# A change to a kernel

A Trainium2 kernel in raw Bass. Each change is traced through the code before it is run; then its result is given, and at the end why.

## The inputs

From the reference program:

~~~python
kernel_name = 'mk_gnn_ffn_d1_gnn_r64_172ed7'
~~~

The reference program's inputs, by name, type and shape:

~~~text
x: float32 [128, 768]
src: int32 [4096]
dst: int32 [4096]
L0_gnn_W1: float32 [768, 6144]
L0_gnn_a_src1: float32 [8, 768]
L0_gnn_a_dst1: float32 [8, 768]
L0_gnn_b1: float32 [6144]
L0_gnn_W2: float32 [6144, 768]
L0_gnn_a_src2: float32 [1, 768]
L0_gnn_a_dst2: float32 [1, 768]
L0_gnn_b2: float32 [768]
L0_ffn_Wg: float32 [768, 8]
L0_ffn_bg: float32 [8]
L0_ffn_W1: float32 [8, 768, 3072]
L0_ffn_b1: float32 [8, 3072]
L0_ffn_W2: float32 [8, 3072, 768]
L0_ffn_b2: float32 [8, 768]
L0_ffn_Wv: float32 [768]
L0_ffn_bv: float32 []
L0_ffn_Wm: float32 [768]
L0_ffn_bm: float32 []
L0_ffn_Wo: float32 [2, 768]
L0_ffn_bo: float32 [768]
L0_ffn_bk_scale: float32 []
~~~

## The kernel

This version passes the check below. Parts that the changes do not touch are left out, as marked.

~~~python
import concourse.bass as bass
from concourse import mybir
from contextlib import ExitStack
P = 128
N = 128
D = 768
HEADS = 8
EDGES = 4096
EXPERTS = 8
HID = 3072
KT = D // P
HB = D // 2
QU = HID // D
CAP = 64
ROUNDS = EXPERTS
SLOTS = 8
GRAINS = 4
KEEP = 12
# ... lines 19 to 21 left out
NEG = -1e30
FAR = 1e18
CL = 8
CH = N // CL
BACK = 32
# ... lines 27 to 32 stand in the diff
def gnn_moe_kernel(nc, x, src, dst, gw1, gas1, gad1, gb1, gw2, gas2, gad2, gb2,
                   wg, bg, w1, b1, w2, b2, wv, bv, wm, bm, wo, bo, bks, out):
    f32, f32r, bf16, i32 = mybir.dt.float32, mybir.dt.float32r, mybir.dt.bfloat16, mybir.dt.int32
    ALU, ACT = mybir.AluOpType, mybir.ActivationFunctionType
    AX = mybir.AxisListType.X
    V, S, G, T = nc.vector, nc.scalar, nc.gpsimd, nc.tensor
    ctx = ExitStack()
    with ctx:
        ctx.enter_context(nc.allow_non_contiguous_dma(reason="the gate's columns, 768 words each"))
        def sem(name):
            return ctx.enter_context(nc.semaphore(name))
# ... lines 44 to 51 left out
        def place(name, shape, dt=f32):
            t = nc.alloc_sbuf_tensor_at(name, shape, dt, offset=top[0])
            top[0] += size(shape, dt)
            return t
        def region(tenants):
            first, end, got = top[0], top[0], []
# ... lines 58 to 88 left out
        x_sb = place("x_sb", [P, D])
# ... lines 90 to 99 left out
        counts = place("counts", [P, P])
        mask_bias = place("mask_bias", [P, P])
# ... lines 102 to 105 left out
        ident = place("ident", [P, P])
        ident_b = place("ident_b", [P, P], bf16)
        later = place("later", [P, P])
        slot_no = place("slot_no", [P, 2, CAP])
        fold = place("fold", [P, CAP])
        ones = place("ones", [P, P])
        edges_i = place("edges_i", [P, 2, EDGES // P], i32)
        edges_f = place("edges_f", [P, 2, EDGES // P])
        gb1_rows = place("gb1_rows", [HEADS * KT, P])
        gb1_T = place("gb1_T", [P, HEADS * KT])
        b1_rows = place("b1_rows", [96, 2, P])
        b1_T = place("b1_T", [P, EXPERTS + 1, QU * KT])
        b1_over = place("b1_over", [P, EXPERTS, QU * KT])
        b2_sb = place("b2_sb", [EXPERTS, D])
        gate_w = place("gate_w", [P, KT, EXPERTS + 1])
        gate_b = place("gate_b", [P, EXPERTS + 1])
# ... lines 122 to 124 left out
        alpha = place("alpha", [P, 2, HEADS])
        alpha2 = place("alpha2", [P, 2, 1])
        small = place("small", [P, 64])
# ... lines 128 to 135 stand in the diff
        route_f = place("route_f", [P, 2])
        route = place("route", [P, 2], i32)
        score_row = place("score_row", [1, 2, P])
        top16 = place("top16", [1, 16])
        keep = place("keep", [P, 1])
# ... lines 141 to 156 left out
        ps = ctx.enter_context(nc.psum_tensor("ps", [P, 8, 512], f32))
        def col(i, n=1):
            return small[:, i:i + n]
        SUM, MEAN, VAR, RSTD, MX, SS, RS = 0, 1, 2, 3, 4, 12, 20
        TOPP, NEGZ, SCORE, THR, VCOL, SMAX, IDX = 28, 29, 30, 31, 32, 33, 34
        raw_in = [sem(f"raw_in{i}") for i in range(SLOTS)]
        used = sem("used")
        x_in, edges_in, small_in = sem("x_in"), sem("edges_in"), sem("small_in")
        row_in = sem("row_in")
        spread = sem("spread")
        iota_done, pool_ones = sem("iota_done"), sem("pool_ones")
        dve_step = sem("dve_step")
        consts = sem("consts")
        var_ready, rstd_ready = sem("var_ready"), sem("rstd_ready")
        xn_ready, xT_done, xT_ready = sem("xn_ready"), sem("xT_done"), sem("xT_ready")
        hot_ready, hot_used = sem("hot_ready"), sem("hot_used")
        bias_done, bias_ready = sem("bias_done"), sem("bias_ready")
        h_ready = sem("h_ready")
        alpha_used = sem("alpha_used")
        att_scores, att_shift, att_exp = sem("att_scores"), sem("att_shift"), sem("att_exp")
        att_prob, att_turned, att_ready = sem("att_prob"), sem("att_turned"), sem("att_ready")
        agg_done, elu_in, elu_exp, elu_ready = sem("agg_done"), sem("elu_in"), sem("elu_exp"), sem("elu_ready")
# ... lines 179 to 184 stand in the diff
        hi_ready, lo_ready, lo_pool = sem("hi_ready"), sem("lo_ready"), sem("lo_pool")
        upper_ready = sem("upper_ready")
        turned, biased_ready, gelu_done, hidden_ready = (sem("turned"), sem("biased_ready"),
                                                         sem("gelu_done"), sem("hidden_ready"))
        y_ready, scattered, ffn_added = sem("y_ready"), sem("scattered"), sem("ffn_added")
        place_ready, place_turned, place_T_ready = (sem("place_ready"), sem("place_turned"),
                                                    sem("place_T_ready"))
        gather_done, gathered_ready = sem("gather_done"), sem("gathered_ready")
        v_ready, v_turned = sem("v_ready"), sem("v_turned")
        cf_init, cf_ready, cf_moved = sem("cf_init"), sem("cf_ready"), sem("cf_moved")
        final_ready, out_done = sem("final_ready"), sem("out_done")
        def used_in(r, pos):
            return GRAINS * (2 * HEADS + 2 * QU * r + pos)
# ... lines 198 to 201 left out
        def _(sp):
            def gnn_half(n):
                unit, half = n // 2, n % 2
                if unit < HEADS:
                    rows_ = gw1[half * 3 * P:(half + 1) * 3 * P, unit * D:(unit + 1) * D]
                else:
# ... lines 208 to 213 stand in the diff
                sp.dma_start(raw[:, n % SLOTS, :, :], gnn_half(n)).then_inc(raw_in[n % SLOTS], 16)
            def load_round(r, e):
                for i in range(ROUND_HALVES):
                    kind, q = UNITS[i // 2]
                    half = i % 2
                    if kind == "up":
                        view = w1[e, half * 3 * P:(half + 1) * 3 * P, q * D:(q + 1) * D]
                    else:
                        view = w2[e, q * D + half * 3 * P:q * D + (half + 1) * 3 * P, :]
                    sp.wait_ge(used, 2 * (GNN_HALVES + ROUND_HALVES * r + i - SLOTS + 1))
# ... lines 224 to 227 left out
            sp.wait_ge(route_ready, 1)
            rounds = sp.value_load(route[0:1, 0:1], min_val=ROUNDS, max_val=ROUNDS + 1)
# ... lines 230 to 233 left out
            sp.wait_ge(final_ready, 1)
            sp.dma_start(out, xc[:, :]).then_inc(out_done, 16)
            sp.wait_ge(out_done, 16)
        @block.gpsimd
        def _(pool):
# ... lines 239 to 250 left out
            G.tensor_tensor(col(RSTD), col(VAR), half_pow[:, :], ALU.pow).then_inc(rstd_ready, 1)
            for i in range(len(pairs)):
# ... lines 253 to 258 left out
                else:
                    target = targets[i - HEADS]
                    if target is wo_rows:
                        pool.wait_ge(alpha_used, HEADS)
# ... lines 263 to 270 left out
            G.tensor_tensor(col(RSTD), col(VAR), half_pow[:, :], ALU.pow).then_inc(rstd_ready, 1)
# ... lines 272 to 276 left out
            for at in range(2):
                for row, sign in ((0, 1.0), (1, 1.0), (2, -1.0), (3, -1.0)):
                    first = 4 * row + 2 * at + row % 2
# ... lines 280 to 282 left out
            def round_(r):
                for pos in range(2 * QU):
                    slot = (2 * pos + 1) % SLOTS
                    pool.wait_ge(hi_ready, GRAINS * (2 * QU * r + pos) + 4)
                    G.tensor_tensor(wlo[:, 3, :, :], raw[:, slot, :, HB:D], whi[:, 3, :, :].bitcast(f32),
                                    ALU.subtract).then_inc(lo_pool, 1)
            pool.wait_ge(route_ready, 1)
            rounds = pool.value_load(route[0:1, 0:1], min_val=ROUNDS, max_val=ROUNDS + 1)
            with pool.Fori(0, rounds) as r:
# ... lines 292 to 298 stand in the diff
                    (gb1_rows[:, :], gb1.rearrange("(j p) -> j p", p=P)),
                    (b1_rows[:, 0, :], b1[0:4, :].rearrange("e (j p) -> (e j) p", p=P)),
                    (b1_rows[:, 1, :], b1[4:8, :].rearrange("e (j p) -> (e j) p", p=P)),
                    (b2_sb[:, :], b2),
                    (gate_w[:, :, 0:EXPERTS], wg.rearrange("(k p) e -> p k e", p=P)),
                    (gate_w[:, :, EXPERTS:EXPERTS + 1], wm.rearrange("(k p) e -> p k e", p=P)),
                    (gate_b[:, 0:EXPERTS], bg.to_broadcast([P, EXPERTS])),
                    (gate_b[:, EXPERTS:EXPERTS + 1], bm.to_broadcast([P, 1])),
# ... lines 307 to 316 stand in the diff
                S.copy(blocks(h_sb[:, h, :]), ps[:, b:b + 2, 0:HB]).then_inc(h_ready, 1)
            def exponents(a, n):
                act.wait_ge(att_shift, a + 1)
                S.activation(att_p[:, 0:n, :], att_e[:, 0:n, :], ACT.Exp).then_inc(att_exp, 1)
# ... lines 321 to 328 stand in the diff
            for k in range(4):
                elu_exponent(k)
            take_head(7)
            for k in range(4, 8):
                elu_exponent(k)
            exponents(1, GROUP)
            for k in range(8, 16):
                elu_exponent(k)
            act.wait_ge(used, GRAINS * 2 * HEADS)
            S.copy(blocks(h2_sb[:, :]), ps[:, 0:2, 0:HB]).then_inc(h2_ready, 1)
            exponents(2, 1)
            act.wait_ge(gate_in, 1)
            S.activation(prob[:, :], prob[:, :], ACT.Exp)
# ... lines 342 to 348 stand in the diff
                        half, b = j // 2, j % 2
                        slot = (2 * pos + half) % SLOTS
                        if b == 0:
                            act.wait_ge(raw_in[slot], 16 * (GNN_HALVES // SLOTS + 2 * r + (2 * pos + half) // SLOTS + 1))
                        act.wait_ge(used, used_in(r, pos - 1) + j + 1)
                        S.copy(whi[:, j, :, :], raw[:, slot, :, b * HB:(b + 1) * HB]).then_inc(hi_ready, 1)
                def take_upper(q):
                    act.wait_ge(used, used_in(r, UNITS.index(("up", q)) + 1))
                    b = 2 * (q % 2)
                    S.copy(blocks(upper[:, q % 2, :]), ps[:, b:b + 2, 0:HB]).then_inc(upper_ready, 1)
                def gelu(q):
                    act.wait_ge(biased_ready, QU * r + q + 1)
                    S.activation(active[:, :, :], biased[:, :, :], ACT.Gelu_apprx_tanh).then_inc(gelu_done, 1)
                for pos, (kind, q) in enumerate(UNITS):
# ... lines 363 to 385 stand in the diff
            def step(ins):
                steps[0] += 1
                ins.then_inc(dve_step, 1)
                dve.wait_ge(dve_step, steps[0])
            dve.wait_ge(iota_done, 2)
# ... lines 391 to 396 stand in the diff
            V.tensor_scalar(e8[:, :], free_f[:, 0:EXPERTS], -float(EXPERTS), None, ALU.add)
            V.tensor_copy(slot_no[:, 0, :], free_f[:, 0:CAP])
            V.tensor_copy(slot_no[:, 1, :], free_f[:, 0:CAP])
            step(V.tensor_scalar(ident[:, :], free_f[:, :], part_f[:, :], None, ALU.is_equal))
            V.tensor_tensor(fold[:, :], ident[:, 0:CAP], ident[:, CAP:2 * CAP], ALU.add).then_inc(consts, 1)
            def normalise(source, i):
                step(V.tensor_scalar(col(MEAN), col(SUM), 1.0 / D, None, ALU.mult))
# ... lines 404 to 406 left out
                V.tensor_scalar(col(VAR), col(SS), 1.0 / D, EPS, ALU.mult, ALU.add).then_inc(var_ready, 1)
                dve.wait_ge(rstd_ready, i)
                V.tensor_scalar(xn[:, :], xc[:, :], col(RSTD), None, ALU.mult).then_inc(xn_ready, 1)
            def take_xT(i):
                dve.wait_ge(xT_done, i)
                V.tensor_copy(xT[:, :, :].rearrange("p (b k) t -> p b (k t)", b=2),
                              ps[:, 5:7, 0:HB]).then_inc(xT_ready, 1)
            dve.wait_ge(x_in, 16)
            step(V.reduce_sum(col(SUM), x_sb[:, :], AX))
            normalise(x_sb, 1)
# ... lines 417 to 423 stand in the diff
                    last = V.tensor_tensor(target[:, :, :], free_f[:, :].unsqueeze(1).to_broadcast([P, 8, P]),
# ... lines 425 to 433 stand in the diff
                for j in range(2):
                    dot = V.tensor_tensor_reduce(out=xc[:, :], in0=h_sb[:, h, :], in1=att_rows[:, h % 2, j, :],
                                                 scale=1.0, scalar=0.0, op0=ALU.mult, op1=ALU.add,
                                                 accum_out=alpha[:, j, h:h + 1])
                    if j == 0:
                        step(dot)
                dot.then_inc(alpha_used, 1)
                dve.wait_ge(alpha_used, h + 1)
            def attention(a, n, dst_alpha, turned_at):
                R = ps[:, 4, 0:n * P].rearrange("p (h s) -> p h s", h=n)
                shape = [P, n, P]
                e, p = att_e[:, 0:n, :], att_p[:, 0:n, :]
                dve.wait_ge(att_scores, a + 1)
                step(V.tensor_tensor(p, R, dst_alpha.unsqueeze(2).to_broadcast(shape), ALU.add))
                step(V.scalar_tensor_tensor(out=e, in0=p, scalar=0.2, in1=p, op0=ALU.mult, op1=ALU.max))
                step(V.tensor_tensor(e, e, mask_bias[:, :].unsqueeze(1).to_broadcast(shape), ALU.add))
                step(V.reduce_max(col(MX, n), e, AX))
                V.tensor_tensor(e, e, col(MX, n).unsqueeze(2).to_broadcast(shape), ALU.subtract).then_inc(att_shift, 1)
                dve.wait_ge(att_exp, a + 1)
                step(V.tensor_tensor(p, p, counts[:, :].unsqueeze(1).to_broadcast(shape), ALU.mult))
                step(V.reduce_sum(col(SS, n), p, AX))
                step(V.reciprocal(col(RS, n), col(SS, n)))
                V.tensor_tensor(p, p, col(RS, n).unsqueeze(2).to_broadcast(shape), ALU.mult).then_inc(att_prob, 1)
                dve.wait_ge(att_turned, a + 1)
                V.tensor_copy(att_T[:, 0:n, :].rearrange("p h s -> p (h s)"), turned_at).then_inc(att_ready, 1)
            def elu(k):
# ... lines 460 to 462 left out
                if k >= 2:
                    dve.wait_ge(elu_ready, k - 1)
                step(V.tensor_tensor(y, ps[:, 5 + k % 2, 0:HB].rearrange("p (j t) -> p j t", j=3),
                                     gb1_T[:, 3 * k:3 * k + 3].unsqueeze(2).to_broadcast(shape), ALU.add))
                V.tensor_scalar(e, y, 0.0, None, ALU.min).then_inc(elu_in, 1)
                step(V.tensor_scalar(y, y, 0.0, None, ALU.max))
                if k % 8:
                    elu_out(k - 1)
            def elu_out(k):
# ... lines 472 to 477 stand in the diff
            V.tensor_scalar(wide_i[:, 0, :], free_i[:, :], 3, None, ALU.logical_shift_right)
            V.tensor_scalar(wide_i[:, 1, :], free_i[:, :], 5, None, ALU.logical_shift_right)
            V.memset(to_forward[:, :], 0.0)
# ... lines 481 to 486 left out
            V.tensor_scalar(step_mask[:, :], free_f[:, 0:CL], shifted[:, 1:2], None, ALU.is_equal)
            V.tensor_scalar(own_chunk[:, :], free_f[0:CP, 0:CH], shifted[0:CP, 2:3], CHUNK_SCALE,
                            ALU.is_equal, ALU.mult)
            V.tensor_scalar(direction[:, 0:1], part_f[0:CP, :], float(CH), None, ALU.is_lt)
            V.tensor_scalar(direction[:, 1:2], part_f[0:CP, :], float(BACK), None, ALU.is_ge)
            V.tensor_scalar(to_chunks[:, :], wide[0:2, 1, 0:CP], part_f[0:2, :], None, ALU.is_equal)
# ... lines 493 to 502 stand in the diff
            for k in range(4):
                elu(k)
            head_alpha(7)
# ... lines 506 to 508 left out
            dve.wait_ge(spread, HEADS + 2)
# ... lines 510 to 515 left out
            dve.wait_ge(spread, HEADS + 1)
# ... lines 517 to 523 left out
            dve.wait_ge(alpha_used, HEADS + 1)
# ... lines 525 to 533 left out
            V.tensor_scalar(prob[:, :], logit[:, 0:EXPERTS], col(SMAX), None, ALU.subtract).then_inc(gate_in, 1)
            dve.wait_ge(gate_exp, 1)
            step(V.reduce_sum(col(SS), prob[:, :], AX))
            step(V.reciprocal(col(RS), col(SS)))
            step(V.tensor_scalar(prob[:, :], prob[:, :], col(RS), None, ALU.mult))
            step(V.reduce_max(col(TOPP), prob[:, :], AX))
# ... lines 540 to 549 stand in the diff
                            None, ALU.is_equal).then_inc(place_ready, 1)
            V.reduce_sum(route_f[:, 0:1], over[:, :], AX)
            step(V.tensor_tensor_reduce(out=best8[:, :], in0=over[:, :], in1=free_f[:, 0:EXPERTS], scale=1.0,
# ... lines 553 to 557 left out
            step(V.tensor_scalar(rank[:, 8:9], rank[:, 8:9], -float(CAP), None, ALU.add))
            V.memset(ffn[:, :], 0.0).then_inc(ffn_added, 1)
            def take_gathered(r_done, bank):
                dve.wait_ge(gather_done, r_done)
                view = ps[:, bank, 0:HB].rearrange("p (k j) -> p k j", k=KT)
                V.tensor_copy(gathered[:, :, 0:CAP], view).then_inc(gathered_ready, 1)
# ... lines 564 to 587 stand in the diff
                dve.wait_ge(scattered, n)
                dve.wait_ge(ffn_added, n)
                V.tensor_tensor(blocks(ffn[:, :]), ps[:, 4:6, 0:HB], blocks(ffn[:, :]),
                                ALU.add).then_inc(ffn_added, 1)
            def round_(r):
                unit0 = 2 * QU * r
                def split_low(pos, grains):
                    for j in grains:
                        half, b = j // 2, j % 2
                        slot = (2 * pos + half) % SLOTS
                        dve.wait_ge(hi_ready, GRAINS * (unit0 + pos) + j + 1)
                        V.tensor_tensor(wlo[:, j, :, :], raw[:, slot, :, b * HB:(b + 1) * HB],
                                        whi[:, j, :, :].bitcast(f32), ALU.subtract).then_inc(lo_ready, 1)
                def add_bias(q):
                    dve.wait_ge(turned, QU * r + q + 1)
# ... lines 603 to 606 left out
                def split_hidden(q):
                    dve.wait_ge(gelu_done, QU * r + q + 1)
                    V.tensor_copy(hidden[:, q % 2, :, 0:CAP], active[:, :, :]).then_inc(hidden_ready, 1)
                    dve.wait_ge(hidden_ready, 2 * (QU * r + q) + 1)
                    V.tensor_tensor(hidden[:, q % 2, :, CAP:P], active[:, :, :],
# ... lines 612 to 620 stand in the diff
                    else:
                        split_low(pos, range(1))
                        add_bias(q)
                        split_low(pos, range(1, 2))
                        split_hidden(q)
                        split_low(pos, range(2, 3))
# ... lines 627 to 629 left out
            rounds = dve.value_load(route[0:1, 0:1], min_val=ROUNDS, max_val=ROUNDS + 1)
            with dve.Fori(0, rounds) as r:
                round_(r)
            dve.wait_ge(scattered, rounds + 1)
            dve.wait_ge(ffn_added, rounds + 1)
            step(V.tensor_tensor(blocks(ffn[:, :]), ps[:, 4:6, 0:HB], blocks(ffn[:, :]), ALU.add))
            dve.wait_ge(spread, HEADS + 4)
# ... lines 637 to 641 left out
            V.tensor_scalar(v_steps[:, :], step_mask[:, :], col(VCOL), None, ALU.mult).then_inc(v_ready, 1)
# ... lines 643 to 702 left out
        def _(pe):
            def turn_x(i):
                pe.wait_ge(xn_ready, i)
                for k in range(KT):
                    last = T.transpose(ps[:, 5 + k // 3, (k % 3) * P:(k % 3 + 1) * P], xn[:, k * P:(k + 1) * P],
                                       ident[:, :])
# ... lines 709 to 734 stand in the diff
                        for b in range(2):
                            last = T.matmul(ps[:, 2 * (h % 2) + b, 0:HB], xT[:, 3 * half + k, :],
                                            raw[:, n % SLOTS, k, b * HB:(b + 1) * HB],
                                            start=(n % 2 == 0 and k == 0), stop=(n % 2 == 1 and k == 2))
                    last.then_inc(used, 2)
            def scores(a, n, source):
                if a:
                    pe.wait_ge(att_ready, a)
                for h in range(n):
                    last = T.matmul(ps[:, 4, h * P:(h + 1) * P], source(h).to_broadcast([P, P]), ident[:, :],
                                    start=True, stop=True)
                last.then_inc(att_scores, 1)
            def turn_weights(a, n, first):
                pe.wait_ge(att_prob, a + 1)
                for h in range(n):
                    last = T.transpose(ps[:, 4, first + h * P:first + (h + 1) * P], att_p[:, h, :], ident[:, :])
                last.then_inc(att_turned, 1)
            def aggregate(k):
                h = k // 2
                pe.wait_ge(att_ready, h // GROUP + 1)
                if k >= 2:
                    pe.wait_ge(elu_in, k - 1)
                for j in range(3):
                    c = (3 * (k % 2) + j) * P
# ... lines 759 to 767 stand in the diff
                        for b in range(2):
                            last = T.matmul(ps[:, b, 0:HB], eluT[:, KT * h + 3 * half + k, :],
                                            raw[:, n % SLOTS, k, b * HB:(b + 1) * HB],
# ... lines 771 to 802 stand in the diff
            turn_weights(2, 1, P)
            pe.wait_ge(att_ready, 3)
            pe.wait_ge(h2_ready, 1)
            for b in range(2):
                last = T.matmul(ps[:, 2 + b, 0:HB], att_T[:, 0, :], h2_sb[:, b * HB:(b + 1) * HB],
                                start=True, stop=True)
            last.then_inc(out2_done, 1)
            turn_x(2)
            pe.wait_ge(xT_ready, 2)
            for k in range(KT):
                last = T.matmul(ps[:, 7, 0:EXPERTS + 1], xT[:, k, :], gate_w[:, k, :], start=(k == 0),
# ... lines 814 to 843 stand in the diff
                        else:
                            pe.wait_ge(lo_pool, unit0 + pos + 1)
                        for k in range(3):
                            for part in (whi, wlo):
                                last = T.matmul(ps[:, bank + b, 0:HB], stationary[:, 3 * half + k, :],
                                                part[:, j, k, :],
# ... lines 850 to 877 stand in the diff
                last.then_inc(scattered, 1)
            pe.wait_ge(route_ready, 1)
# ... lines 880 to 885 stand in the diff
            pe.wait_ge(cf_ready, 1)
            T.matmul(ps[0:2, 7, 0:16 * CH], direction[:, :], cf_m[:, :, :].rearrange("p c m -> p (c m)"),
                     start=True, stop=True).then_inc(cf_moved, 1)
            pe.wait_ge(cf_ready, 2)
            T.matmul(ps[0:CP, 7, 0:4 * CH], to_chunks[:, :], cf_s[:, :, :].rearrange("p c m -> p (c m)"),
# ... lines 891 to 923 left out
~~~

## The check

Each version is built for the chip and then run in the instruction-level simulator with its race detector on. The run must end, and the outputs must be finite and agree with the reference within bounds. A version can fail by a data race, a semaphore race, a deadlock, NaN or inf, wrong values, a read of memory that it has not written, or a refusal by the build. The simulator fills memory that was never written with NaN and refuses most reads of bytes that still belong to an earlier tile. The race detector takes semaphore waits and drains, with what follows from them, as order. Queue order serves between TensorE's matmuls and transposes, except in the row-tile case below; on another engine it does not order a compute instruction's write after an earlier compute instruction's read, whatever the distance. It also counts as data races, when nothing orders them, two engines on one PSUM bank and 32-partition quadrant, reads included; two matmuls from different row tiles of one tiling mode into one bank and quadrant; and two Pool instructions in which different Q7 cores both read or both write the same 16 partitions, the cores being counted from each operand's start partition. A wait on an engine's compute instruction covers its earlier compute instructions. Most reads of SBUF or PSUM bytes last written under another tensor's name are refused, padding included.

## Change 1, to the kernel above

~~~diff
--- before.py
+++ after.py
@@ -27,6 +27,7 @@
 CP = BACK + CH
 CHUNK_SCALE = 2.3 ** -CL
 GROUP = 4
+SMALL = 10
 GNN_HALVES = 2 * 2 * HEADS
 ROUND_HALVES = 2 * 2 * QU
 UNITS = [("up", 0), ("up", 1), ("down", 0), ("up", 2), ("down", 1), ("up", 3), ("down", 2), ("down", 3)]
@@ -128,8 +129,8 @@
         e8 = place("e8", [P, EXPERTS])
         logit = place("logit", [P, EXPERTS + 1])
         prob = place("prob", [P, EXPERTS])
-        hot = place("hot", [P, EXPERTS])
-        hot_T = place("hot_T", [EXPERTS, P])
+        hot_wide = place("hot_wide", [P, P])
+        hot = hot_wide[:, 0:EXPERTS]
         best8 = place("best8", [P, EXPERTS])
         rank = place("rank", [P, EXPERTS + 2])
         over = place("over", [P, EXPERTS])
@@ -179,6 +180,7 @@
         h2_ready, out2_done = sem("h2_ready"), sem("out2_done")
         logit_done, gate_in, gate_exp = sem("logit_done"), sem("gate_in"), sem("gate_exp")
         onehot_ready, rank_done, hot_T_ready = sem("onehot_ready"), sem("rank_done"), sem("hot_T_ready")
+        b2_ready = sem("b2_ready")
         route_ready, score_exp = sem("route_ready"), sem("score_exp")
         score_ready, score_turned, thr_ready, thr_done = (sem("score_ready"), sem("score_turned"),
                                                           sem("thr_ready"), sem("thr_done"))
@@ -208,6 +210,7 @@
                     at = (unit - HEADS) * D + half * 3 * P
                     rows_ = gw2[at:at + 3 * P, :]
                 return rows_.rearrange("(k p) c -> p k c", p=P)
+            sp.dma_start(x_sb[:, :], x).then_inc(x_in, 16)
             for n in range(GNN_HALVES):
                 if n >= SLOTS:
                     sp.wait_ge(used, 2 * (n - SLOTS + 1))
@@ -292,7 +295,6 @@
                 round_(r)
         @block.scalar
         def _(act):
-            act.dma_start(x_sb[:, :], x).then_inc(x_in, 16)
             act.dma_start(edges_i[:, 0, :], src.rearrange("(p j) -> p j", p=P)).then_inc(edges_in, 16)
             act.dma_start(edges_i[:, 1, :], dst.rearrange("(p j) -> p j", p=P)).then_inc(edges_in, 16)
             for target, view in (
@@ -307,10 +309,6 @@
                     (bv_c[:, :], bv.to_broadcast([P, 1])),
                     (bk_c[:, :], bks.to_broadcast([P, 1]))):
                 act.dma_start(target, view).then_inc(small_in, 16)
-            act.wait_ge(bias_done, 1)
-            S.copy(gb1_T[:, :], ps[:, 7, 128:128 + HEADS * KT])
-            S.copy(b1_T[:, 0:EXPERTS, :].rearrange("p (g e) j -> p g (e j)", g=2),
-                   ps[:, 7, 192:384].rearrange("p (g j) -> p g j", g=2)).then_inc(bias_ready, 1)
             def take_head(h):
                 act.wait_ge(used, GRAINS * (h + 1))
                 b = 2 * (h % 2)
@@ -321,8 +319,13 @@
             def elu_exponent(k):
                 act.wait_ge(elu_in, k + 1)
                 S.activation(elu_e[:, k % 2, :, :], elu_e[:, k % 2, :, :], ACT.Exp).then_inc(elu_exp, 1)
-            for h in range(5):
+            for h in range(4):
                 take_head(h)
+            act.wait_ge(bias_done, 1)
+            S.copy(gb1_T[:, :], ps[:, 4, 0:HEADS * KT])
+            S.copy(b1_T[:, 0:EXPERTS, :].rearrange("p (g e) j -> p g (e j)", g=2),
+                   ps[:, 4, 192:384].rearrange("p (g j) -> p g j", g=2)).then_inc(bias_ready, 1)
+            take_head(4)
             exponents(0, GROUP)
             take_head(5)
             take_head(6)
@@ -342,7 +345,7 @@
             S.activation(col(SCORE), logit[:, EXPERTS:EXPERTS + 1], ACT.Exp, scale=-1.0).then_inc(gate_exp, 1)
             act.wait_ge(rank_done, 1)
             act.wait_ge(place_ready, 1)
-            S.copy(hot_T[:, :], ps[0:EXPERTS, 7, 128:256]).then_inc(hot_T_ready, 1)
+            S.copy(place_T[:, :], ps[:, 7, 128:256]).then_inc(hot_T_ready, 1)
             def round_(r):
                 def split_high(pos, grains):
                     for j in grains:
@@ -363,23 +366,29 @@
                     if kind == "up":
                         split_high(pos, range(GRAINS))
                         if q == 0:
-                            act.wait_ge(place_turned, r + 1)
-                            S.copy(place_T[:, :], ps[:, 5, HB:512]).then_inc(place_T_ready, 1)
-                        if 1 <= q:
+                            take_y(r)
+                        else:
                             take_upper(q - 1)
                     else:
                         split_high(pos, range(2))
                         gelu(q)
-                        split_high(pos, range(2, GRAINS))
+                        split_high(pos, range(2, 3))
+                        if q == 0:
+                            act.wait_ge(place_turned, r + 1)
+                            S.copy(place_T[:, :], ps[:, 5, HB:512]).then_inc(place_T_ready, 1)
                         if q == QU - 2:
                             take_upper(QU - 1)
-                act.wait_ge(used, used_in(r, 2 * QU))
+                        split_high(pos, range(3, GRAINS))
+            def take_y(n):
+                act.wait_ge(used, used_in(n, 0))
                 S.copy(blocks(y_sb[:, :]), ps[:, 6:8, 0:HB]).then_inc(y_ready, 1)
+            act.wait_ge(b2_ready, 1)
             S.preload_act_table(ACT.Gelu_apprx_tanh)
             act.wait_ge(route_ready, 1)
             rounds = act.value_load(route[0:1, 0:1], min_val=ROUNDS, max_val=ROUNDS + 1)
             with act.Fori(0, rounds) as r:
                 round_(r)
+            take_y(rounds)
         @block.vector
         def _(dve):
             steps = [0]
@@ -391,6 +400,7 @@
             V.tensor_copy(free_f[:, :], free_i[:, :])
             V.memset(ones[:, :], 1.0)
             V.memset(rank[:, EXPERTS + 1:EXPERTS + 2], -1.0)
+            V.memset(hot_wide[:, EXPERTS:P], 0.0)
             step(V.tensor_copy(part_f[:, :], part_i[:, :]))
             V.tensor_scalar(later[:, :], free_f[:, :], part_f[:, :], None, ALU.is_gt)
             V.tensor_scalar(ident_b[:, :], free_f[:, :], part_f[:, :], None, ALU.is_equal)
@@ -417,7 +427,7 @@
             take_xT(1)
             dve.wait_ge(edges_in, 32)
             step(V.tensor_copy(edges_f[:, :, :], edges_i[:, :, :]))
-            for c in range(4):
+            def hot_edges(c):
                 if c:
                     dve.wait_ge(hot_used, c)
                 for j, target in ((0, src_hot), (1, dst_hot)):
@@ -425,9 +435,10 @@
                                            edges_f[:, j, 8 * c:8 * c + 8].unsqueeze(2).to_broadcast([P, 8, P]),
                                            ALU.is_equal)
                 last.then_inc(hot_ready, 1)
-            dve.wait_ge(hot_used, 4)
-            V.tensor_copy(counts[:, :], ps[:, 7, 0:P])
-            V.tensor_scalar(mask_bias[:, :], ps[:, 7, 0:P], 0.0, NEG, ALU.is_equal, ALU.mult)
+            def take_counts():
+                dve.wait_ge(hot_used, 4)
+                V.tensor_copy(counts[:, :], ps[:, 7, 0:P])
+                step(V.tensor_scalar(mask_bias[:, :], ps[:, 7, 0:P], 0.0, NEG, ALU.is_equal, ALU.mult))
             def head_alpha(h):
                 dve.wait_ge(h_ready, h + 1)
                 dve.wait_ge(spread, h + 1)
@@ -472,6 +483,7 @@
                 dve.wait_ge(elu_exp, k + 1)
                 V.scalar_tensor_tensor(out=eluT[:, 3 * k:3 * k + 3, :], in0=elu_e[:, k % 2, :, :], scalar=-1.0,
                                        in1=elu_y[:, k % 2, :, :], op0=ALU.add, op1=ALU.add).then_inc(elu_ready, 1)
+            hot_edges(0)
             V.tensor_scalar(shifted_i[:, 0:1], part_i[:, :], 3, None, ALU.logical_shift_right)
             V.tensor_scalar(shifted_i[:, 1:2], part_i[:, :], CL - 1, None, ALU.bitwise_and)
             V.tensor_scalar(shifted_i[:, 2:3], part_i[:, :], CH - 1, None, ALU.bitwise_and)
@@ -493,10 +505,13 @@
             V.tensor_scalar(turn_back[:, :], free_f[0:CP, 0:CH], part_f[0:CP, :], None, ALU.add)
             step(V.tensor_scalar(to_nodes[:, :], wide[0:CH, 0, :], part_f[0:CH, :], None, ALU.is_equal))
             V.tensor_scalar(turn_back[:, :], turn_back[:, :], float(CP - 1), None, ALU.is_equal)
-            for h in range(4):
+            for h in range(3):
                 head_alpha(h)
+                hot_edges(h + 1)
+            head_alpha(3)
+            take_counts()
+            attention(0, GROUP, alpha[:, 1, 0:GROUP], ps[:, 4, 0:512])
             head_alpha(4)
-            attention(0, GROUP, alpha[:, 1, 0:GROUP], ps[:, 4, 0:512])
             head_alpha(5)
             head_alpha(6)
             dve.wait_ge(bias_ready, 1)
@@ -540,10 +555,10 @@
             step(V.scalar_tensor_tensor(out=best8[:, :], in0=prob[:, :], scalar=col(TOPP), in1=e8[:, :],
                                         op0=ALU.is_equal, op1=ALU.mult))
             step(V.tensor_reduce(col(IDX), best8[:, :], AX, ALU.min))
-            V.tensor_scalar(hot[:, :], e8[:, :], col(IDX), None, ALU.is_equal).then_inc(onehot_ready, 1)
+            V.tensor_scalar(hot, e8[:, :], col(IDX), None, ALU.is_equal).then_inc(onehot_ready, 1)
             dve.wait_ge(rank_done, 1)
             V.tensor_scalar(over[:, :], ps[:, 7, 24:32], float(CAP), None, ALU.is_gt)
-            step(V.scalar_tensor_tensor(out=best8[:, :], in0=ps[:, 7, 16:24], scalar=1.0, in1=hot[:, :],
+            step(V.scalar_tensor_tensor(out=best8[:, :], in0=ps[:, 7, 16:24], scalar=1.0, in1=hot,
                                         op0=ALU.add, op1=ALU.mult))
             step(V.tensor_scalar(rank[:, 0:EXPERTS], best8[:, :], -1.0, None, ALU.add))
             V.tensor_scalar(place_now[:, :], slot_no[:, :, :].rearrange("p a j -> p (a j)"), rank[:, 0:1],
@@ -564,24 +579,24 @@
                 dve.wait_ge(gathered_ready, 2 * r_done - 1)
                 V.tensor_tensor(gathered[:, :, CAP:P], view, gathered[:, :, 0:CAP].bitcast(f32),
                                 ALU.subtract).then_inc(gathered_ready, 1)
-            take_gathered(1, 6)
+            take_gathered(1, 5)
             step(V.tensor_tensor(b1_over[:, :, :], b1_T[:, 0:EXPERTS, :],
                                  over[:, :].unsqueeze(2).to_broadcast([P, EXPERTS, QU * KT]), ALU.mult))
             step(V.reduce_sum(b1_T[:, EXPERTS, :], b1_over[:, :, :].rearrange("p e j -> p j e"), AX))
             step(V.tensor_scalar(col(SCORE), col(SCORE), 1.0, None, ALU.add))
             V.reciprocal(col(SCORE), col(SCORE)).then_inc(score_ready, 1)
             dve.wait_ge(score_turned, 1)
-            step(V.tensor_copy(score_row[:, 0, :], ps[0:1, 7, 256:384]))
+            step(V.tensor_copy(score_row[:, 0, :], ps[0:1, 3, 0:P]))
             step(V.max(top16[:, 0:8], score_row[:, 0, :]))
             step(V.match_replace(out=score_row[:, 1, :], in_to_replace=top16[:, 0:8],
                                  in_values=score_row[:, 0, :], imm_value=-1.0))
             V.max(top16[:, 8:16], score_row[:, 1, :]).then_inc(thr_ready, 1)
             dve.wait_ge(thr_done, 1)
-            step(V.tensor_scalar(keep[:, :], col(SCORE), ps[:, 7, 32:33], None, ALU.is_ge))
+            step(V.tensor_scalar(keep[:, :], col(SCORE), ps[:, 3, P:P + 1], None, ALU.is_ge))
             V.tensor_scalar(own_step[:, :], step_mask[:, :], keep[:, :], None, ALU.mult)
             dve.wait_ge(spread, HEADS + 3)
             V.tensor_scalar(wo_rows[:, 1, :], wo_rows[:, 1, :], -1.0, None, ALU.mult)
-            dve.wait_ge(small_in, 16 * 10)
+            dve.wait_ge(small_in, 16 * SMALL)
             V.scalar_tensor_tensor(out=x1[:, :], in0=bias_rows[:, 1, :], scalar=bk_c[:, :], in1=x1[:, :],
                                    op0=ALU.mult, op1=ALU.add)
             def add_ffn(n):
@@ -612,9 +627,11 @@
                                     hidden[:, q % 2, :, 0:CAP].bitcast(f32), ALU.subtract).then_inc(hidden_ready, 1)
                 for pos, (kind, q) in enumerate(UNITS):
                     if kind == "up":
-                        split_low(pos, range(3))
-                        if q == 0:
+                        split_low(pos, range(1))
+                        if q == 1:
                             add_ffn(r + 1)
+                        split_low(pos, range(1, 3))
+                        if q == 2:
                             dve.wait_ge(place_turned, r + 1)
                             V.tensor_scalar(place_now[:, :], slot_no[:, :, :].rearrange("p a j -> p (a j)"),
                                             rank[:, bass.ds(r + 1, 1)], None, ALU.is_equal).then_inc(place_ready, 1)
@@ -709,26 +726,12 @@
                 last.then_inc(xT_done, 1)
             pe.wait_ge(consts, 1)
             turn_x(1)
-            pe.wait_ge(small_in, 16 * 10)
-            T.transpose(ps[:, 7, 128:128 + HEADS * KT], gb1_rows[:, :], ident[0:HEADS * KT, 0:HEADS * KT])
-            for g in range(2):
-                last = T.transpose(ps[:, 7, 192 + 96 * g:288 + 96 * g], b1_rows[:, g, :], ident[0:96, 0:96])
-            last.then_inc(bias_done, 1)
-            pe.wait_ge(bias_ready, 1)
-            for c in range(4):
-                pe.wait_ge(hot_ready, c + 1)
-                for j in range(8):
-                    last = T.matmul(ps[:, 7, 0:P], dst_hot[:, j, :], src_hot[:, j, :],
-                                    start=(c == 0 and j == 0), stop=False)
-                if c == 3:
-                    last = T.matmul(ps[:, 7, 0:P], ident_b[:, :], ident_b[:, :], start=False, stop=True)
-                last.then_inc(hot_used, 1)
             def raw_ready(n):
                 pe.wait_ge(raw_in[n % SLOTS], 16 * (n // SLOTS + 1))
-            def head_up(h):
-                if h >= 2:
+            def head_up(h, halves=(0, 1)):
+                if h >= 2 and 0 in halves:
                     pe.wait_ge(h_ready, h - 1)
-                for half in range(2):
+                for half in halves:
                     n = 2 * h + half
                     raw_ready(n)
                     for k in range(3):
@@ -759,9 +762,9 @@
                     last = T.matmul(ps[:, 5 + k % 2, j * P:(j + 1) * P], h_sb[:, h, c:c + P],
                                     att_T[:, h % GROUP, :], start=True, stop=True)
                 last.then_inc(agg_done, 1)
-            def head_down(h):
-                pe.wait_ge(elu_ready, 2 * (h + 1))
-                for half in range(2):
+            def head_down(h, halves=(0, 1)):
+                for half in halves:
+                    pe.wait_ge(elu_ready, 2 * h + half + 1)
                     n = 2 * (HEADS + h) + half
                     raw_ready(n)
                     for k in range(3):
@@ -771,32 +774,66 @@
                                             start=(h == 0 and half == 0 and k == 0),
                                             stop=(h == HEADS - 1 and half == 1 and k == 2))
                     last.then_inc(used, 2)
+            def turn_biases():
+                pe.wait_ge(small_in, 16 * SMALL)
+                T.transpose(ps[:, 4, 0:HEADS * KT], gb1_rows[:, :], ident[0:HEADS * KT, 0:HEADS * KT])
+                for g in range(2):
+                    last = T.transpose(ps[:, 4, 192 + 96 * g:288 + 96 * g], b1_rows[:, g, :], ident[0:96, 0:96])
+                last.then_inc(bias_done, 1)
+            def count_edges(c):
+                pe.wait_ge(hot_ready, c + 1)
+                for j in range(8):
+                    last = T.matmul(ps[:, 7, 0:P], dst_hot[:, j, :], src_hot[:, j, :],
+                                    start=(c == 0 and j == 0), stop=False)
+                if c == 3:
+                    last = T.matmul(ps[:, 7, 0:P], ident_b[:, :], ident_b[:, :], start=False, stop=True)
+                last.then_inc(hot_used, 1)
             pe.wait_ge(xT_ready, 1)
-            for h in range(5):
+            for h in range(4):
                 head_up(h)
+                count_edges(h)
+            head_up(4, [0])
+            turn_biases()
+            head_up(4, [1])
+            pe.wait_ge(bias_ready, 1)
             pe.wait_ge(alpha_used, GROUP)
             scores(0, GROUP, lambda h: alpha[:, 0, h:h + 1])
             head_up(5)
+            head_up(6, [0])
             turn_weights(0, GROUP, 0)
-            head_up(6)
-            for k in range(4):
-                aggregate(k)
-            head_up(7)
-            for k in range(4, 8):
-                aggregate(k)
+            head_up(6, [1])
+            aggregate(0)
+            aggregate(1)
+            head_up(7, [0])
+            aggregate(2)
+            aggregate(3)
+            head_up(7, [1])
+            aggregate(4)
+            aggregate(5)
             pe.wait_ge(h_ready, HEADS - 1)
-            head_down(0)
+            head_down(0, [0])
+            aggregate(6)
+            aggregate(7)
+            head_down(0, [1])
             pe.wait_ge(alpha_used, HEADS)
             scores(1, GROUP, lambda h: alpha[:, 0, GROUP + h:GROUP + h + 1])
             head_down(1)
+            head_down(2, [0])
             turn_weights(1, GROUP, 0)
-            head_down(2)
-            for k in range(8, 12):
-                aggregate(k)
-            head_down(3)
-            for k in range(12, 16):
-                aggregate(k)
-            for h in range(4, HEADS):
+            head_down(2, [1])
+            aggregate(8)
+            aggregate(9)
+            head_down(3, [0])
+            aggregate(10)
+            aggregate(11)
+            head_down(3, [1])
+            aggregate(12)
+            aggregate(13)
+            head_down(4, [0])
+            aggregate(14)
+            aggregate(15)
+            head_down(4, [1])
+            for h in range(5, HEADS):
                 head_down(h)
             pe.wait_ge(alpha_used, HEADS + 1)
             scores(2, 1, lambda h: alpha2[:, 0, :])
@@ -814,30 +851,30 @@
                                 stop=(k == KT - 1))
             last.then_inc(logit_done, 1)
             pe.wait_ge(onehot_ready, 1)
-            T.matmul(ps[:, 7, 16:24], later[:, :], hot[:, :], start=True, stop=True)
-            T.matmul(ps[:, 7, 24:32], ones[:, :], hot[:, :], start=True, stop=True)
-            T.transpose(ps[0:EXPERTS, 7, 128:256], hot[:, :], ident[:, :]).then_inc(rank_done, 1)
+            T.matmul(ps[:, 7, 16:24], later[:, :], hot, start=True, stop=True)
+            T.matmul(ps[:, 7, 24:32], ones[:, :], hot, start=True, stop=True)
+            T.transpose(ps[:, 7, 128:256], hot_wide[:, :], ident[:, :]).then_inc(rank_done, 1)
+            pe.wait_ge(hot_T_ready, 1)
+            for b in range(2):
+                last = T.matmul(ps[:, 6 + b, 0:HB], ident[0:EXPERTS, :], b2_sb[:, b * HB:(b + 1) * HB],
+                                start=True, stop=True)
+            last.then_inc(b2_ready, 1)
             def gather(bank):
                 for k in range(KT):
                     last = T.matmul(ps[:, bank, k * CAP:(k + 1) * CAP], xn[:, k * P:(k + 1) * P],
                                     place_now[:, 0:CAP], start=True, stop=True)
                 last.then_inc(gather_done, 1)
             pe.wait_ge(place_ready, 1)
-            gather(6)
-            pe.wait_ge(hot_T_ready, 1)
-            for b in range(2):
-                last = T.matmul(ps[:, 4 + b, 0:HB], hot_T[:, :], b2_sb[:, b * HB:(b + 1) * HB],
-                                start=True, stop=True)
-            last.then_inc(scattered, 1)
+            gather(5)
             pe.wait_ge(score_ready, 1)
-            T.matmul(ps[0:1, 7, 256:384], col(SCORE), ident[:, :], start=True, stop=True).then_inc(score_turned, 1)
+            T.matmul(ps[0:1, 3, 0:P], col(SCORE), ident[:, :], start=True, stop=True).then_inc(score_turned, 1)
             pe.wait_ge(thr_ready, 1)
-            T.matmul(ps[:, 7, 32:33], ones[0:1, :], top16[0:1, KEEP - 1:KEEP], start=True,
+            T.matmul(ps[:, 3, P:P + 1], ones[0:1, :], top16[0:1, KEEP - 1:KEEP], start=True,
                      stop=True).then_inc(thr_done, 1)
             def round_(r):
                 unit0 = 2 * QU * r
-                def stream(pos, stationary, bank, first, last_):
-                    for j in range(GRAINS):
+                def stream(pos, stationary, bank, first, last_, grains=range(GRAINS)):
+                    for j in grains:
                         half, b = j // 2, j % 2
                         if j < 3:
                             pe.wait_ge(lo_ready, 3 * (unit0 + pos) + j + 1)
@@ -850,28 +887,43 @@
                                                 start=(first and half == 0 and k == 0 and part is whi),
                                                 stop=(last_ and half == 1 and k == 2 and part is wlo))
                         last.then_inc(used, 1)
-                for pos, (kind, q) in enumerate(UNITS):
-                    if kind == "up":
-                        if q == 0:
-                            pe.wait_ge(gathered_ready, 2 * r + 2)
-                        stream(pos, gathered, 2 * (q % 2), True, True)
-                        if q == 0:
-                            pe.wait_ge(ffn_added, r + 2)
-                            T.transpose(ps[:, 5, HB:512], place_now[:, :], ident[:, :]).then_inc(place_turned, 1)
-                        if q == QU - 1:
-                            pe.wait_ge(place_ready, r + 2)
-                            pe.wait_ge(place_T_ready, r + 1)
-                            gather(5)
-                    else:
-                        pe.wait_ge(upper_ready, QU * r + q + 1)
-                        for k in range(KT):
-                            last = T.matmul(ps[:, 4, k * CAP:(k + 1) * CAP], upper[:, q % 2, k * P:(k + 1) * P],
-                                            fold[:, :], start=True, stop=True)
-                        last.then_inc(turned, 1)
+                def turn_upper(q):
+                    pe.wait_ge(upper_ready, QU * r + q + 1)
+                    for k in range(KT):
+                        last = T.matmul(ps[:, 4, k * CAP:(k + 1) * CAP], upper[:, q % 2, k * P:(k + 1) * P],
+                                        fold[:, :], start=True, stop=True)
+                    last.then_inc(turned, 1)
+                def up(q, grains):
+                    stream(UNITS.index(("up", q)), gathered, 2 * (q % 2), True, True, grains)
+                def down(q, grains):
+                    if 0 in grains:
                         pe.wait_ge(hidden_ready, 2 * (QU * r + q + 1))
-                        stream(pos, hidden[:, q % 2, :, :], 6, q == 0, q == QU - 1)
-                pe.wait_ge(y_ready, r + 1)
-                pe.wait_ge(gathered_ready, 2 * r + 4)
+                    stream(UNITS.index(("down", q)), hidden[:, q % 2, :, :], 6, q == 0, q == QU - 1, grains)
+                pe.wait_ge(gathered_ready, 2 * r + 2)
+                up(0, range(GRAINS))
+                scatter(r)
+                up(1, range(3))
+                pe.wait_ge(ffn_added, r + 2)
+                T.transpose(ps[:, 5, HB:512], place_now[:, :], ident[:, :]).then_inc(place_turned, 1)
+                turn_upper(0)
+                up(1, range(3, GRAINS))
+                down(0, range(GRAINS))
+                up(2, range(2))
+                turn_upper(1)
+                up(2, range(2, GRAINS))
+                down(1, range(GRAINS))
+                up(3, range(2))
+                turn_upper(2)
+                up(3, range(2, GRAINS))
+                pe.wait_ge(place_ready, r + 2)
+                pe.wait_ge(place_T_ready, r + 1)
+                gather(5)
+                down(2, range(2))
+                turn_upper(3)
+                down(2, range(2, GRAINS))
+                down(3, range(GRAINS))
+            def scatter(n):
+                pe.wait_ge(y_ready, n + 1)
                 for b in range(2):
                     last = T.matmul(ps[:, 4 + b, 0:HB], place_T[:, :], y_sb[:, b * HB:(b + 1) * HB],
                                     start=True, stop=True)
@@ -880,6 +932,7 @@
             rounds = pe.value_load(route[0:1, 0:1], min_val=ROUNDS, max_val=ROUNDS + 1)
             with pe.Fori(0, rounds) as r:
                 round_(r)
+            scatter(rounds)
             pe.wait_ge(v_ready, 1)
             T.matmul(ps[0:CP, 7, 0:CL], to_forward[:, :], v_steps[:, :], start=True, stop=False)
             T.matmul(ps[0:CP, 7, 0:CL], to_back[:, :], v_steps[:, ::-1], start=False, stop=True).then_inc(v_turned, 1)
~~~

### Trace

1. Hunks in order.
- `SMALL = 10` names the old literal.
- `hot` becomes columns 0:8 of `hot_wide` [P,P]; `hot_T` goes.
- New semaphore `b2_ready`.
- The x load moves from the ACT queue to SP.
- The bias copies on ACT read bank 4 instead of 7, after `take_head(3)`.
- ACT copies `place_T` from bank 7, 128:256.
- ACT round: `take_y` at the head of a round, `place_T` at down 0, and a final `take_y(rounds)`.
- DVE: `hot_edges(c)` and `take_counts` are spread among the heads; first gather in bank 5; score and threshold in bank 3; `add_ffn` at up 1; `place_now` at up 2.
- PE: `count_edges`, `turn_biases`, half-head splits; b2 goes into banks 6 and 7 as a y; rounds reordered; `scatter(n)` deferred by a round; the wait `gathered_ready, 2 * r + 4` is dropped.

2. Space and legality. `hot_wide` takes 512 B per partition where `hot` and `hot_T` took 32 and 512, so there is no growth. Its columns 8:128 come from `V.memset(hot_wide[:, EXPERTS:P], 0.0)`, its columns 0:8 from the op with `onehot_ready`, and PE waits `onehot_ready`. Everything is written under its own name. The b2 matmul has K=8, M=128, N=384, which fits one bank. Closed.

3. Up phase. PE runs `head_up(h); count_edges(h)` for h=0..3. For c=0, `hot_edges(0)` waits for no count. For c=1, DVE needs `h_ready` 1, which needs used 4, reached by `head_up(0)`. For c=3, `hot_edges(3)` follows `head_alpha(2)`: `h_ready` 3, used 12, reached before `count_edges(3)`. No cycle. Rewriting `src_hot` waits `hot_used, c`.
Does any write fall into the open accumulation group in bank 7? Heads use banks 0-3 and biases now use bank 4, so no `start` clears its bits; the Trainium skill's PSUM page makes that per bank and quadrant.

4. Bank 4. `turn_biases` follows `head_up(4, [0])`, whose first half waits `h_ready` 3. ACT takes heads 0..3 (used 16 is reached), waits `bias_done`, copies, and increments `bias_ready`. PE waits `bias_ready` before `scores(0, ...)` writes bank 4. ACT takes head 4 after that, and used 20 comes from `head_up(4, [1])`, which PE issues without `bias_ready`. No cycle, no collision.

5. Attention and ELU. `take_counts` waits `hot_used` 4, and its step covers `counts` and `mask_bias`. `attention(0)` now precedes `head_alpha(4)`; PE's `scores` needs only `alpha_used` 4. `turn_weights(0)` follows `head_up(6, [0])`, which needs `h_ready` 5; ACT's `take_head(4)` precedes its exponents, so this is met. `aggregate(2)` needs `elu_in` 1; DVE reaches `elu(0)` after `head_alpha(6)`, needing used 28, reached by `head_up(6, [1])`.
`head_down(0, [0])` needs `elu_ready` 1 and reads eluT 0..2, exactly block k=0; half 1 needs 2. `head_down(0)` writes banks 0 and 1 only after `h_ready` 7. `head_down(2, [0])` needs `elu_ready` 5 before `turn_weights(1)`; ACT's `elu_exponent` 4..7 precede `exponents(1)`, so the ELU chain does not need the second attention. Lines 506 to 508 and 510 to 515 are left out; the visible ACT order fits this. Heads stay in raw order, so `used` still matches the SP waits.

6. Routing. ACT waits `rank_done` and `place_ready` 1 before copying `place_T`; DVE's reads of bank 7 at 16:32 precede `place_ready`. PE waits `hot_T_ready`, so overwriting bank 7 with b2 is ordered against both readers. `gather(5)` follows `turn_x(2)`, whose data DVE took before `xT_ready` 2. `place_T` rows 0..7 hold the one-hot and the rest zeros; y rows 0..7 hold b2 and the rest zeros, so `scatter(0)` yields the old bias term.
Bank 3: out2 is read by DVE before the score is formed; `up(1)` overwrites bank 3 after `lo_ready` of pos 1, which follows DVE's read of `ps[:, 3, P:P + 1]`. Closed.

7. First round, r=0. ACT splits pos 0, then `take_y(0)` waits used 64, with `b2_ready` waited earlier. PE streams `up(0)` into banks 0 and 1, then `scatter(0)` waits `y_ready` 1 and writes banks 4 and 5. Bank 5's gather was read before `gathered_ready` 2, waited at the top. DVE at up 1 adds after `scattered` 1 and `ffn_added` 1, giving 2; PE waits 2 after three grains of `up(1)`. Those grains need `lo_ready` 1 and 2 of pos 1, which DVE issues after `add_ffn`; scatter precedes them on PE. No cycle.
The transpose then overwrites bank 5's upper part, and `turn_upper(0)` overwrites bank 4, both after `ffn_added` 2. ACT at pos 2 runs grains 0 and 1, `gelu(0)`, grain 2, then `place_turned` 1; grain 2 needs `up(1)` grain 2, already before the transpose. `place_T` is overwritten after `place_turned`, hence after `scatter(0)` read it.

8. Middle of a round. Could `turn_upper(2)` wait on its own stream? It needs `upper_ready` 4r+3; ACT gives that after splitting all of pos 5, which needs only the used counts of pos 4, already finished. For `turn_upper(3)`, ACT needs all of pos 5 used; `up(3)` is complete. `gelu(2)` precedes pos 6 grain 2, but needs only `turned` 4r+3, already issued. `add_bias(q)` finishes before `hidden_ready`, which PE waits before the next write of bank 4. `up(2)` reuses banks 0 and 1 after `turn_upper(0)` waited for the evacuation. `place_now` is rewritten at up 2 after `place_turned`; `gather(5)` waits `place_ready` r+2 and `place_T_ready` r+1. Closed.

9. Later rounds. `take_y(r)` waits `used_in(r, 0)`, after `scatter(r-1)` on PE, so `y_sb` is free; `down(0)` restarts banks 6 and 7 only after `scatter(r)` waited `y_ready`. With 8 rounds: `y_ready` reaches 9, and `scattered` 9 and `ffn_added` 9 match DVE's waits for `rounds + 1`.

10. The dropped `gathered_ready, 2 * r + 4`. Inside the loop the next round's `2 * r + 2` replaces it. After the last round `scatter(rounds)` writes bank 5, and the last `take_gathered` reads bank 5 on DVE. Is that read ordered? PE's `down(3)` waits `lo_ready` of pos 7, which covers every earlier DVE instruction. If `take_gathered` sits at pos 6, where the gather is first useful, it is covered; if it comes after pos 7's last split, nothing orders it and a bank race results. The call is in lines 627 to 629, left out. This one stays open.

11. The x load on SP still increments `x_in` by 16, and DVE waits 16. The small loads still number ten.

12. Weighing: no printed line produces a fault. The riskiest new access is the last `scatter(rounds)` into bank 5; closing it rests on the `lo_ready` waits of `down(3)` and on an unprinted position. The other reorderings close on named waits. A pass is the likelier forecast, with a PSUM data race as the alternative.

Verdict before the run: it passes the check (chance of passing: 71 in 100).

### Result

The version passed the check.

## Why change 1 passed

A near version failed with a data race:

~~~text
PsumBankConflict: PSUM bank conflict (core 0): PE WRITE(ps) and the earlier Activation READ(ps) both use PSUM bank 7, partitions 0-31, and nothing orders them: the earlier instruction is Activation instruction #50 and engine PE is only synchronized with Activation instructions through #45.
Prior Instruction I-795 : ACT TensorCopy wait:S[used]>=R[Activation_tmp_792] out=[dt.float32@y_sb_61_set:[[768, 128], [1, 768]]] in=[dt.float32@ps_set+3072:[[4096, 128], [512, 2], [1, 384]]]  update:S[y_ready]++1
[cut]
~~~

From that version to this one:

~~~diff
--- before.py
+++ after.py
@@ -587,5 +587,5 @@
             V.reciprocal(col(SCORE), col(SCORE)).then_inc(score_ready, 1)
             dve.wait_ge(score_turned, 1)
-            step(V.tensor_copy(score_row[:, 0, :], ps[0:1, 7, 256:384]))
+            step(V.tensor_copy(score_row[:, 0, :], ps[0:1, 3, 0:P]))
             step(V.max(top16[:, 0:8], score_row[:, 0, :]))
             step(V.match_replace(out=score_row[:, 1, :], in_to_replace=top16[:, 0:8],
@@ -593,5 +593,5 @@
             V.max(top16[:, 8:16], score_row[:, 1, :]).then_inc(thr_ready, 1)
             dve.wait_ge(thr_done, 1)
-            step(V.tensor_scalar(keep[:, :], col(SCORE), ps[:, 7, 32:33], None, ALU.is_ge))
+            step(V.tensor_scalar(keep[:, :], col(SCORE), ps[:, 3, P:P + 1], None, ALU.is_ge))
             V.tensor_scalar(own_step[:, :], step_mask[:, :], keep[:, :], None, ALU.mult)
             dve.wait_ge(spread, HEADS + 3)
@@ -868,7 +868,7 @@
             gather(5)
             pe.wait_ge(score_ready, 1)
-            T.matmul(ps[0:1, 7, 256:384], col(SCORE), ident[:, :], start=True, stop=True).then_inc(score_turned, 1)
+            T.matmul(ps[0:1, 3, 0:P], col(SCORE), ident[:, :], start=True, stop=True).then_inc(score_turned, 1)
             pe.wait_ge(thr_ready, 1)
-            T.matmul(ps[:, 7, 32:33], ones[0:1, :], top16[0:1, KEEP - 1:KEEP], start=True,
+            T.matmul(ps[:, 3, P:P + 1], ones[0:1, :], top16[0:1, KEEP - 1:KEEP], start=True,
                      stop=True).then_inc(thr_done, 1)
             def round_(r):
~~~

The weak spot is the start-up value in banks 6 and 7. PE puts the b2 product there and increments `b2_ready`; ACT reads it in `take_y(0)` through `ps[:, 6:8, 0:HB]`. PE waits for that read only in `scatter`, at `pe.wait_ge(y_ready, n + 1)`.

Between these, PE still does the score and threshold matmuls. In the near version both write bank 7, at 256:384 and 32:33, inside the 0:384 that ACT reads. Their waits, `score_ready` and `thr_ready`, come from DVE, and no printed line ties them to that ACT copy. The message names the ACT copy updating `y_ready` and a PE write in bank 7. It does not name the PE instruction; the score matmul is likely, since only these bank 7 writes differ. Such a write could also replace b2 sums (not run).

Here both go to bank 3, whose out2 values DVE reads earlier, and `up(1)` reuses it after `lo_ready`. Bank 7 is next written by `down(0)`, after `scatter(0)` has waited `y_ready`.

Before the change bank 7 was safe for the score: b2 went to banks 4 and 5, and PE waited `hot_T_ready`. The rule, two engines on one bank and quadrant need an order, comes from the message and the Trainium skill's PSUM page.

On a chip. No chip run of this version is shown, and a pass in the simulator leaves that open.

The trace in hindsight. The forecast was right. Step 6 decided it by closing bank 3, with step 9 noting that `down(0)` restarts banks 6 and 7 only after `y_ready`. The trace never asked why the score left bank 7, so the hazard between b2_ready and `y_ready` that the near version hit was not named. Step 12 ranked the last `scatter(rounds)` as riskiest instead. Recounted: `used_in(0, 0)` is 64, and eight rounds give nine `y_ready`, nine `scattered` and nine `ffn_added`.

Steps 5 and 10 rested partly on left-out lines. The pass settles step 10's doubt for the simulator: the last `take_gathered` read of bank 5 is ordered before `scatter(rounds)`.

To carry over. When a change parks a value in PSUM banks for a later read by another engine, list every write to those banks until the producer waits for that read, small one-column matmuls included.
